# A change to a kernel

A Trainium2 kernel in raw Bass. Each change is traced through the code before it is run; then its result is given, and at the end why.

## The inputs

The reference program's inputs, by name, type and shape:

~~~text
x: float32 [3125, 64]
src: int32 [100000]
dst: int32 [100000]
edge_attr_128: float32 [100000, 128]
edge_attr_64: float32 [100000, 64]
edge_type_32: int32 [100000]
L0_gnn_relation_weight: float32 [32, 64, 64]
L0_gnn_res_w1: float32 [64, 64]
L0_gnn_res_w2: float32 [64, 64]
L2_gnn_W_f: float32 [256, 64]
L2_gnn_b_f: float32 [64]
L2_gnn_W_s: float32 [256, 64]
L2_gnn_b_s: float32 [64]
L3_gnn_W1l: float32 [64, 320]
L3_gnn_b1l: float32 [320]
L3_gnn_W1r: float32 [64, 320]
L3_gnn_b1r: float32 [320]
L3_gnn_att1: float32 [5, 64]
L3_gnn_bias1: float32 [64]
L3_gnn_W2l: float32 [64, 320]
L3_gnn_b2l: float32 [320]
L3_gnn_W2r: float32 [64, 320]
L3_gnn_b2r: float32 [320]
L3_gnn_att2: float32 [5, 64]
L3_gnn_bias2: float32 [64]
L3_gnn_Wfc: float32 [64, 64]
L3_gnn_bfc: float32 [64]
~~~

## The kernel

This version passes the check below. Parts that the changes do not touch are left out, as marked.

~~~python
from contextlib import ExitStack, contextmanager
import concourse.bass as bass
from concourse import mybir
P = 128
N, D = 3125, 64
E = 100000
R = 32
H = 5
HD = H * D
DE = 128
NB = N // 125
NR = P * NB
# ... lines 13 to 17 left out
K = 28
NCH = J // K
CE = 128
CH = EP // CE
# ... lines 22 to 25 left out
NT = 57
S = NT * TS
SP = 95
SQ = S // SP
assert S >= CH + N // WD + 1 and SP * SQ == S and NB % WD == 0
EG = 4
CW = P * EG
NC = EP // CW
WN = NB
NWIN = N // WN
WC = WN * H
LP, LQ = 108, 3
LS = LP * LQ
U = 6
FP = 16
assert LS >= NC + NWIN + 1 and LS % (2 * U) == 0 and NC % 2 == 0
WR = 42
# ... lines 43 to 45 left out
KC = 12
# ... lines 47 to 50 left out
CR, CQ = 112, J // 112
PN, BP = 4, 8
NP = 1568
assert NP >= J + N // PN + 1 and NP % (BP * NCH) == 0 and NP % CR == 0 and PN * R == P
assert CR * CQ == J and NK * KC == JX and NK % 2 == 0 and 3 * WR <= P and XC >= NWR and XC <= CR
# ... lines 56 to 61 left out
class Chain:
    def __init__(self, eng, sem):
        self.eng, self.sem, self.n, self.turn = eng, sem, 0, None
    def count(self):
        return self.n if self.turn is None else self.turn + self.n
# ... lines 67 to 70 left out
    def wait(self, at=None):
        self.eng.wait_ge(self.sem, self.count() if at is None else at)
# ... lines 73 to 75 left out
    def begin(self, i, each):
        self.before, self.each, self.turn = self.n, each, i * each
    def end(self, turns):
        assert self.n - self.before == self.each, (self.n - self.before, self.each)
        self.n = self.before + self.each * turns
        self.turn = None
class Space:
# ... lines 83 to 87 left out
    def ps(self, name, shape, dt=f32):
        return self.ctx.enter_context(self.nc.psum_tensor(self.own(name), shape, dt))
# ... lines 90 to 110 left out
def setup(nc, g, a):
# ... lines 112 to 122 left out
    with phase(nc) as s:
# ... lines 124 to 129 left out
        psR = s.ps("psR", [P, 2, 256])
        loaded = s.sem("loaded")
        cleared = s.sem("cleared")
        made = s.sem("made")
# ... lines 134 to 200 left out
def gather_columns(pool, table, width, index, stage, buf, c, i, k, done, staged):
    c.link(pool.tensor_copy(stage[:, k, :], index[:, bass.ds((i * 2 + k) * K, K)]))
    pool.sem_inc(staged, 1)
    for j in range(K):
        pool.indirect_dma_start(buf[:, k, j, 0:width] if width == buf.shape[3] else buf[:, k, j, D:2 * D], None,
                                table, bass.IndirectOffsetOnAxis(stage[:, k, j:j + 1], 0)).then_inc(done[k], 16)
def first_tables(nc, g, a):
    g.hpST, g.same = g.pairs.sb("hpST", [P, J], i32), g.pairs.sb("same", [P, NP])
    g.pair_rel, g.pair_base = g.pairs.sb("pair_rel", [1, NP], i32), g.pairs.sb("pair_base", [1, NP // BP], i32)
    g.last_pair = g.pairs.sb("last_pair", [1, J], i32)
    g.colsT, g.iotaB = g.hot.sb("colsT", [P, 2, S], bf16), g.hot.sb("iotaB", [P, P], bf16)
    PT = NP // CR
    with phase(nc) as t:
# ... lines 214 to 216 left out
        psT, psH = t.ps("psT", [D, 2, 512]), t.ps("psH", [P, 2, 1024])
# ... lines 218 to 224 left out
        last, last_i = t.sb("last", [CR, CQ]), t.sb("last_i", [CR, CQ], i32)
        upto, pair_i, pair = t.sb("upto", [CR, J]), t.sb("pair_i", [CR, PT + 1], i32), t.sb("pair", [CR, PT + 1])
        column, same = t.sb("column", [CR, PT + 1]), t.sb("same_p", [CR, PT])
# ... lines 228 to 237 left out
        win, begin = t.sb("win", [P, CH]), t.sb("begin", [P, CH])
# ... lines 239 to 241 left out
        before = t.sb("before", [P, max(SQ, PT) + 1, CH], bf16)
# ... lines 243 to 246 left out
        psX = t.ps("psX", [P, 2, 512])
        loaded, made, dve, cols, wide, spread, cols_turned, taken, rows_in, grouped, group_out = (
            t.sem(n) for n in ("loaded", "made", "dve", "cols", "wide", "spread", "cols_turned", "taken", "rows_in",
                               "grouped", "group_out"))
        got_rows, got_keys = t.pool_sem(g, 0), t.pool_sem(g, 1)
        chunks_of = lambda ap: ap.rearrange("(p q e) -> p q e", p=CR, e=CE)
        with nc.Block() as block:
            @block.sync
            def _(sp):
# ... lines 256 to 271 left out
                sp.dma_start(g.pair_same.rearrange("(p t) -> p t", p=CR), same[:, :]).then_inc(place_out, 16)
                sp.dma_start(g.pair_group.rearrange("(p t) -> p t", p=CR), pgroup_i[:, :]).then_inc(place_out, 16)
                sp.wait_ge(place_out, 32)
                sp.dma_start(g.same[:, :], g.pair_same.partition_broadcast(P)).then_inc(place_in, 16)
                sp.dma_start(g.pair_rel[:, :], g.pair_group.rearrange("(o n) -> o n", o=1)).then_inc(place_in, 16)
# ... lines 277 to 310 left out
            def _(pe):
                for b in range(NB):
# ... lines 313 to 317 left out
                    for h in range(2):
                        if b >= 1:
                            pe.wait_ge(half_out[h], b)
                        for q in range(2):
                            end = pe.matmul(psH[:, h, q * 512:(q + 1) * 512], xT[:, b % 2, :],
                                            w[:, (2 * h + q) * 512:(2 * h + q + 1) * 512], start=True, stop=True)
                        end.then_inc(half_made[h], 1)
                    if b == 1:
                        pe.wait_ge(wide, 1)
                        for q in range(7):
                            at = (q % 4) * (CH // 7)
                            end = pe.matmul(psX[:, q // 4, at:at + CH // 7], ones[0:CH // 7, :], diag[:, q, :],
                                            start=True, stop=True)
                        end.then_inc(spread, 1)
                pe.wait_ge(hidden, 1)
                pe.wait_ge(cols, 1)
                for q in range(CQ):
                    end = pe.transpose(psX[:, q // 4, (q % 4) * CR:(q % 4 + 1) * CR], hps[:, q, :], g.ident[0:CR, 0:CR])
                end.then_inc(turned, 1)
# ... lines 337 to 374 left out
            def _(v):
# ... lines 376 to 382 left out
                c.mark(v.tensor_copy(begin[:, :], chunk_i[:, :, :].rearrange("p q c -> p (q c)")))
# ... lines 384 to 404 left out
                c.link(v.tensor_tensor(begin[:, :], begin[:, :], win[:, :], ALU.add))
                def chunks(out, bounds, at, rows, n):
                    c.link(v.tensor_tensor(before[0:rows, 0:n, :], bounds[0:rows, :].unsqueeze(1).to_broadcast([rows, n, CH]),
                                           at[:, :].unsqueeze(2).to_broadcast([rows, n, CH]), ALU.is_le))
                    c.link(v.tensor_reduce(out[:, :], before[0:rows, 0:n, :], X, ALU.add))
                    c.link(v.tensor_scalar(out[:, :], out[:, :], -1.0, None, ALU.add))
                chunks(chG, begin, stepG, SP, SQ)
# ... lines 412 to 415 left out
                c.link(v.tensor_tensor(before[0:CR, 0:PT + 1, :], upto[:, :].unsqueeze(1).to_broadcast([CR, PT + 1, J]),
                                       pair[:, :].unsqueeze(2).to_broadcast([CR, PT + 1, J]), ALU.is_lt))
                c.link(v.tensor_reduce(column[:, :], before[0:CR, 0:PT + 1, :], X, ALU.add))
                c.link(v.tensor_scalar(column[:, :], column[:, :], float(J - 1), None, ALU.min))
                c.mark(v.tensor_copy(column_i[:, :], column[:, 1:PT + 1]))
                c.mark(v.tensor_tensor(same[:, :], column[:, 1:PT + 1], column[:, 0:PT], ALU.is_equal))
# ... lines 422 to 424 left out
                chunks(chR, begin, stepR, SP, SQ + 1)
# ... lines 426 to 446 left out
                c.link(v.tensor_copy(g.pair_base[:, :], g.pair_rel[:, 0:NP:BP]))
                rel = g.pair_rel[:, :].rearrange("o (b i) -> o b i", i=BP)
                c.mark(v.tensor_tensor(rel, rel, g.pair_base[:, :].unsqueeze(2).to_broadcast([1, NP // BP, BP]), ALU.subtract))
# ... lines 450 to 454 left out
                for q in range(CQ):
                    c.mark(v.tensor_copy(g.hpST[:, q:J:CQ], psX[:, q // 4, (q % 4) * CR:(q % 4 + 1) * CR]))
                c.wait()
                v.sem_inc(hidden_out, 1)
                for q in range(SQ):
                    v.wait_ge(cols_turned, q + 1)
                    v.tensor_copy(g.colsT[:, 0, q * SP:(q + 1) * SP], psX[:, q % 2, 0:SP])
                    v.tensor_copy(g.colsT[:, 1, q * SP:(q + 1) * SP], psX[:, q % 2, P:P + SP]).then_inc(taken, 1)
                v.wait_ge(taken, SQ)
# ... lines 464 to 470 stand in the diff
        self.hot = s.sb("hot", [P, 2, 2 * TS, P], bf16)
        self.tile = s.sb("tile", [P, 2, NB, TC], bf16)
        self.ps, self.iota = s.ps("psA", [P, self.RING, 512]), s.ps("ps_iota", [P, P])
        self.hot_made, self.hot_used, self.stored = (
            [s.sem(f"{n}{k}") for k in range(2)] for n in ("hot_made", "hot_used", "tile_stored"))
        self.counted, self.moved = s.sem("counted"), s.sem("moved")
    def one_hots(self, c, v, tile, k, turn):
        v.wait_ge(self.hot_used[k], turn + 1)
        at = bass.ds(tile * TS, TS) if not isinstance(tile, int) else slice(tile * TS, (tile + 1) * TS)
        c.link(v.tensor_copy(self.cols[:, k], self.g.colsT[:, :, at]))
        v.tensor_tensor(self.hot[:, k], self.cols[:, k].rearrange("p n s -> p (n s)").unsqueeze(2).to_broadcast([P, 2 * TS, P]),
                        self.iota[:, :].unsqueeze(1).to_broadcast([P, 2 * TS, P]), ALU.is_equal).then_inc(self.hot_made[k], 1)
# ... lines 483 to 487 left out
    def products(self, pe, before, r, n, turn):
        NG, GS, k = self.NG, self.GS, r % 2
        if n == 0:
            pe.wait_ge(self.hot_made[k], turn + 1)
        pe.wait_ge(self.moved, before * NG + n + 1)
        for j in range(min(GS, TS - n * GS)):
            st = n * GS + j
            last = pe.matmul(self.ps[:, (r * NG + n) % self.RING, j * TC:(j + 1) * TC], self.hot[:, k, st, :],
                             self.hot[:, k, TS + st, 0:TC], start=True, stop=True)
        last.then_inc(self.counted, 1)
        if n == NG - 1:
            pe.wait_ge(self.counted, before * NG + NG)
            pe.sem_inc(self.hot_used[k], 1)
    def act_begin(self, act):
        act.sem_inc(self.moved, self.RING)
        for k in range(2):
            act.sem_inc(self.stored[k], 16)
    def move(self, act, before, r, n, turn):
# ... lines 506 to 508 left out
        act.wait_ge(self.counted, before * self.NG + n + 1)
        act.activation(self.tile[:, k, :, n * self.GS * WD:(n * self.GS + m) * WD],
                       self.ps[:, (r * self.NG + n) % self.RING, 0:m * TC].rearrange("p (s a) -> p a s", a=NB),
                       ACT.Copy).then_inc(self.moved, 1)
    def store(self, sp, before, k):
        sp.wait_ge(self.moved, before * self.NG + (self.NG + self.RING))
        at = bass.ds(before * P, P) if not isinstance(before, int) else slice(before * P, (before + 1) * P)
        sp.dma_start(self.g.adj[at, :], self.tile[:, k].rearrange("p a c -> p (a c)")).then_inc(self.stored[k], 16)
    def sp_end(self, sp):
        sp.wait_ge(self.stored[0], ((NT + 1) // 2 + 1) * 16)
        sp.wait_ge(self.stored[1], (NT // 2 + 1) * 16)
def relation_rows(nc, g, a):
    M = NP // BP // NCH
    PC, W = M * BP, BP * CE
    LAST = NCH // 2 - 1
    TB = 4
    assert M * BP * NCH == NP and 2 * Tiles.NG == 2 * M and TB * (NCH // 2) == NT - 1
    with phase(nc) as s:
        stage, rows = s.sb("stage_i", [P, 2, K], i32), s.sb("rows_s", [P, 2, K, 2 * D])
        locs, near = s.sb("pair_loc", [P, 2, PC * CE], bf16), s.sb("near", [P, 2, W], bf16)
# ... lines 529 to 535 stand in the diff
        dve_c, copied, staged, numbered, laned, told = (
            s.sem(n) for n in ("dve_c", "copied", "staged", "numbered", "laned", "told"))
        paired, neared, hot_ready, chained = (s.sem(n) for n in ("paired", "neared", "hot_ready", "chained"))
        tiles = Tiles(nc, g, s)
        batch = lambda i, n: i * (2 * M) + n
        blocks = g.hpx[0:NR * R, :].rearrange("(n r) c -> r n c", r=PN * R)
        with nc.Block() as block:
            @block.sync
            def _(sp):
                for k in range(2):
                    sp.sem_inc(run_out[k], 16)
                def load_locs(x, k):
# ... lines 548 to 554 stand in the diff
                        x = i * 2 + k
                        base = nc.values_load_multi_w_load_instructions(
                            g.pair_base[0:1, bass.ds(x * M, M)], engines=[mybir.EngineType.SP], min_val=0, max_val=NR // PN - BP,
                            skip_runtime_bounds_check_because="bounded where the table is made")[1]
                        for m in range(M):
                            n = k * M + m
                            sp.wait_ge(paired, batch(i, n) + 1)
                            sp.dma_start(window[:, n % 2], blocks[:, bass.ds(base[m], BP), 0:D]).then_inc(window_in[n % 2], 16)
                            if m == 2:
                                if not (last and k == 1):
                                    sp.wait_ge(hot_ready, x * M + 1)
                                    load_locs(x + 1, 1 - k)
                                if not (first and k == 0):
                                    tiles.store(sp, i * TB + (2 * k - 1), 1)
                            if m == 4 and not (first and k == 0):
                                store_runs(x - 1, 1 - k)
                            if m == 6:
                                tiles.store(sp, i * TB + 2 * k, 0)
                load_locs(0, 0)
                turn(0, True, False)
                with sp.Fori(1, LAST) as i:
                    turn(i, False, False)
                turn(LAST, False, True)
                tiles.store(sp, NT - 2, 1)
                store_runs(NCH - 1, 1)
                tiles.store(sp, NT - 1, 0)
                tiles.sp_end(sp)
                for k in range(2):
                    sp.wait_ge(run_out[k], (NCH // 2 + 1) * 16)
            @block.gpsimd
            def _(pool):
                c = Chain(pool, copied)
                pool.iota(lane_i[:, :], pattern=[[1, 1]], base=0, channel_multiplier=-1).then_inc(numbered, 1)
                with pool.Fori(0, NCH // 2) as i:
                    c.begin(i, 2)
                    for k in range(2):
                        pool.wait_ge(t_out[k], i * 16 + 16)
                        pool.wait_ge(x_out[k], i * 16 + 16)
                        gather_columns(pool, g.hpx, 2 * D, g.hpST, stage, rows, c, i, k, got, staged)
                c.end(NCH // 2)
            @block.tensor
            def _(pe):
                tiles.pe_begin(pe)
                pe.sem_inc(paired, 2)
                with pe.Fori(0, NCH // 2) as i:
                    for n in range(2 * M):
                        k, m = divmod(n, M)
                        rel = nc.values_load_multi_w_load_instructions(
                            g.pair_rel[0:1, bass.ds(batch(i, n) * BP, BP)], engines=[mybir.EngineType.PE], min_val=0, max_val=BP - 1,
                            skip_runtime_bounds_check_because="bounded where the table is made")[1]
                        pe.wait_ge(window_in[n % 2], i * (16 * M) + (n // 2 + 1) * 16)
# ... lines 606 to 612 stand in the diff
                        for at in (2 * m, 2 * m + 1):
                            r, part = 2 * k + at // Tiles.NG, at % Tiles.NG
                            tiles.products(pe, i * TB + r, r, part, i * (TB // 2) + r // 2)
                for part in range(Tiles.NG):
                    tiles.products(pe, NT - 1, 0, part, NT // 2)
            @block.scalar
            def _(act):
                for k in range(2):
                    act.sem_inc(t_out[k], 16)
                    act.sem_inc(x_out[k], 16)
                tiles.act_begin(act)
                act.wait_ge(laned, 1)
                def pair_hots(i, n):
                    k, m = divmod(n, M)
                    if m == 0:
                        act.wait_ge(locs_in[k], i * 16 + 16)
                    act.wait_ge(paired, batch(i, n) + 1)
                    act.activation(near[:, n % 2, :], locs[:, k, m * W:(m + 1) * W], ACT.Abs, bias=lane[:, 0:1]).then_inc(neared, 1)
                    act.wait_ge(neared, batch(i, n) + 1)
                    act.activation(hot[:, n % 2, :], near[:, n % 2, :], ACT.Relu, bias=1.0, scale=-1.0).then_inc(hot_ready, 1)
                def turn(i, last):
                    for n in range(2 * M):
                        k, m = divmod(n, M)
                        if n + 1 < 2 * M:
# ... lines 637 to 639 left out
                        for at in (2 * m, 2 * m + 1):
                            r, part = 2 * k + at // Tiles.NG, at % Tiles.NG
                            tiles.move(act, i * TB + r, r, part, i * (TB // 2) + r // 2)
                        if m == M - 1:
# ... lines 644 to 649 left out
                pair_hots(0, 0)
                with act.Fori(0, LAST) as i:
                    turn(i, False)
                turn(LAST, True)
                for part in range(Tiles.NG):
                    tiles.move(act, NT - 1, 0, part, NT // 2)
                for k in range(2):
                    act.wait_ge(t_out[k], (NCH // 2 + 1) * 16)
                    act.wait_ge(x_out[k], (NCH // 2 + 1) * 16)
# ... lines 659 to 665 stand in the diff
                tiles.dve_begin(c, v)
                tiles.one_hots(c, v, 0, 0, 0)
                def runs(i, n):
                    k, m = divmod(n, M)
                    if m == 0:
                        v.tensor_copy(same[:, k, :], g.same[:, bass.ds((i * 2 + k) * PC, PC)]).then_inc(told, 1)
                        v.wait_ge(told, i * 2 + k + 1)
                        v.wait_ge(run_out[k], i * 16 + 16)
# ... lines 674 to 682 stand in the diff
                    c.begin(i, TB)
                    c.turn = i * TB + before
                    c.n = 0
                    for n in range(2 * M):
                        k, m = divmod(n, M)
                        runs(i, n)
                        if m == 1:
                            tiles.one_hots(c, v, i * TB + (2 * k + 1), 1, i * (TB // 2) + k)
                        if m == 5:
                            tiles.one_hots(c, v, i * TB + (2 * k + 2), 0, i * (TB // 2) + (k + 1))
                    c.n += before
                c.end(NCH // 2)
def relation_scores(nc, g):
    B, HK = 4, K // 2
    TURNS = NCH // B
    with phase(nc) as s:
        dst_z, ef, t = (s.sb(n, [P, B, K, D]) for n in ("dst_z", "ef", "t_z"))
        sc, sj, rows = s.sb("sc", [P, B, K]), s.sb("sj", [P, J]), s.sb("score_r", [CR, CQ, CE])
        psS = s.ps("psS", [P, 2, 512])
        hotP, hotB = s.sb("hotP", [P, 2, K, P], bf16), s.sb("hotB", [P, 2, K, NB], bf16)
        cols, w = s.sb("cols", [P, 2, 2, K], bf16), s.sb("w", [P, 10, NB])
        dstF, dstP, dstB = s.sb("dstF", [P, J]), s.sb("dstP", [P, J]), s.sb("dstB", [P, J])
        iotaI, iotaB = s.sb("iotaI", [P, P], i32), s.sb("iotaB", [P, P], bf16)
        nodeI, nodeF = s.sb("nodeI", [P, NB], i32), s.sb("nodeF", [P, NB])
        ones, lower, zero = s.sb("ones", [P, P]), s.sb("lower", [P, P]), s.sb("zero", [P, P], bf16)
        psC, psE = s.ps("psC", [P, 512]), s.ps("psE", [P, 512])
        hot, counted = ([s.sem(f"{n}{k}") for k in range(2)] for n in ("hot", "counted"))
        made, dve, degrees, total, before, sq, sqd = (
            s.sem(n) for n in ("made", "dve", "degrees", "total", "before", "sq", "sqd"))
# ... lines 712 to 715 left out
        def load_dst(eng, engine, x, k, lo):
            at = nc.values_load_multi_w_load_instructions(
                g.last_pair[0:1, bass.ds(x * K + lo, HK)], engines=[engine], min_val=0, max_val=NP - 1,
                skip_runtime_bounds_check_because="bounded where the table is made")[1]
# ... lines 720 to 722 left out
        with nc.Block() as block:
            @block.sync
            def _(sp):
                with sp.Fori(0, TURNS) as i:
                    for k in range(B):
# ... lines 728 to 732 left out
                        load_dst(sp, mybir.EngineType.SP, x, k, 0)
# ... lines 734 to 749 left out
            def _(act):
                for k in range(B):
                    load_dst(act, mybir.EngineType.Activation, k, k, HK)
                def turn(i, last):
                    for k in range(B):
# ... lines 755 to 757 left out
                        if not last:
                            load_dst(act, mybir.EngineType.Activation, x + B, k, HK)
                with act.Fori(0, TURNS - 1) as i:
# ... lines 761 to 765 left out
            def _(v):
# ... lines 767 to 776 left out
                def count(i, k):
# ... lines 778 to 781 left out
                    v.tensor_tensor(hotP[:, h], cols[:, h, 0, :].unsqueeze(2).to_broadcast([P, K, P]),
                                    iotaB[:, :].unsqueeze(1).to_broadcast([P, K, P]), ALU.is_equal).then_inc(hot[h], 1)
                    v.tensor_tensor(hotB[:, h], cols[:, h, 1, :].unsqueeze(2).to_broadcast([P, K, NB]),
                                    iotaB[:, 0:NB].unsqueeze(1).to_broadcast([P, K, NB]), ALU.is_equal).then_inc(hot[h], 1)
# ... lines 786 to 808 left out
                with v.Fori(0, TURNS - 1) as i:
                    c.begin(i, 2 * B)
# ... lines 811 to 814 left out
                c.end(TURNS - 1)
                turn(TURNS - 1, True)
                for h in range(2):
                    v.wait_ge(turned, h + 1)
                    lo, hi = (0, 4) if h == 0 else (4, CQ)
                    end = v.tensor_copy(rows[:, lo:hi, :], psS[0:CR, h, 0:(hi - lo) * CE].rearrange("r (q e) -> r q e", e=CE))
                end.then_inc(moved, 1)
                deg, cum, tot, start, has = (w[:, n, :] for n in range(5))
                t1, q, cross, end, t2 = (w[:, n, :] for n in range(5, 10))
# ... lines 824 to 833 left out
                v.wait_ge(before, 1)
                c.link(v.tensor_copy(tot[:, 1:2], psE[:, 0:1]))
                c.link(v.tensor_scalar(end, cum, tot[:, 1:2], -1.0, ALU.add, ALU.add))
                c.mark(v.tensor_scalar(g.nothas[:, :], has, -1.0, 1.0, ALU.mult, ALU.add))
                c.link(v.scalar_tensor_tensor(start, deg, -1.0, end, ALU.mult, ALU.add))
                c.link(v.tensor_scalar(start, start, 1.0, None, ALU.add))
                c.link(v.tensor_scalar(q, end, 1.0 / J, -(0.5 - 0.5 / J), ALU.mult, ALU.add))
# ... lines 841 to 845 left out
                c.link(v.tensor_scalar(t2, end, -float(EP), None, ALU.add))
# ... lines 847 to 858 left out
            def _(pe):
# ... lines 860 to 863 left out
                with pe.Fori(0, NCH // 2) as i:
                    for h in range(2):
                        pe.wait_ge(hot[h], i * 2 + 2)
# ... lines 867 to 872 left out
                pe.wait_ge(scored, NCH)
                for q in range(CQ):
                    end = pe.transpose(psS[0:CR, q // 4, (q % 4) * CE:(q % 4 + 1) * CE], sj[:, q * CR:(q + 1) * CR], g.ident[:, :])
                    if q in (3, CQ - 1):
                        end.then_inc(turned, 1)
                pe.wait_ge(made, 5)
                pe.wait_ge(total, 1)
                pe.matmul(psE[:, 0:1], lower[:, :], w[:, 2, 0:1], start=True, stop=True).then_inc(before, 1)
def carry_over(nc, g, s, heads, first, last, out, combine):
# ... lines 882 to 885 left out
    ps = s.ps("ps_carry", [P, 2, P])
    pt = s.ps("ps_carried", [P, 2, D])
    ready, turned, scanned, back, chain = (s.sem(f"carry_{n}") for n in ("ready", "turned", "scanned", "back", "chain"))
    with nc.Block() as block:
        @block.vector
        def _(v):
# ... lines 892 to 901 left out
            v.tensor_tensor_scan(left[0:heads, 1:P + 1], flag[0:heads, 0, :], ps[0:heads, 0, :], neutral, op, combine)
            v.tensor_tensor_scan(right[0:heads, 0:P][:, ::-1], flag[0:heads, 1, ::-1], ps[0:heads, 1, ::-1], neutral,
# ... lines 904 to 907 left out
        def _(pe):
            pe.transpose(ps[0:heads, 0, :], last, g.ident[:, :])
            pe.transpose(ps[0:heads, 1, :], first, g.ident[:, :]).then_inc(turned, 1)
# ... lines 911 to 913 left out
def softmax(nc, g, heads, selfs=None):
    for stage, combine in (("max", ALU.max), ("sum", ALU.add)):
        with phase(nc) as s:
# ... lines 917 to 939 left out
            with nc.Block() as block:
                @block.vector
                def _(v):
                    c = Chain(v, chain)
                    c.n = (3 if stage == "max" else 0) + 5 * heads
                    if stage == "max":
# ... lines 946 to 949 left out
                        if selfs is not None:
# ... lines 951 to 954 left out
                    else:
# ... lines 956 to 959 left out
                        if selfs is not None:
# ... lines 961 to 963 left out
                        if selfs is not None:
                            c.mark(v.tensor_tensor(selfs, selfs, total[:, :, :], ALU.mult))
                        c.link(v.tensor_tensor(g.score[:, 0:heads, :], g.score[:, 0:heads, :], total[:, :, :], ALU.mult))
                if stage == "max":
                    @block.scalar
                    def _(act):
                        act.wait_ge(shifted, 1)
                        if selfs is not None:
                            act.activation(selfs, selfs, ACT.Exp).then_inc(exped, 1)
                        act.activation(g.score[:, 0:heads, :], g.score[:, 0:heads, :], ACT.Exp).then_inc(exped, 1)
def scan_columns(v, out, data, prev, cont, first, last):
    for f in range(first, last):
        end = v.tensor_tensor_scan(out[:, :, f], cont, data[:, :, f], prev[:, f:f + 1], ALU.mult, ALU.add)
    return end
class Sums:
    def __init__(self, g, s, queue_sems):
        self.g = g
        self.msg, self.sums = (s.sb(n, [P, 2, D, K]) for n in ("msg", "sums"))
        self.flags = s.ps("flags", [P, 512])
# ... lines 983 to 1014 left out
    def store_all(self, eng):
        for k in range(2):
            eng.sem_inc(self.free[k], 1)
        with eng.Fori(0, NCH // 2) as i:
# ... lines 1019 to 1022 left out
def weighted_sums(nc, g):
    with phase(nc) as s:
        rows, ws = s.sb("rows", [P, 2, K, D]), s.sb("ws", [P, 2, K])
        sums = Sums(g, s, [s.pool_sem(g, k) for k in range(2)])
        flags = s.ps("flags_w", [P, 2, 512])
# ... lines 1028 to 1030 left out
        with nc.Block() as block:
            @block.sync
            def _(sp):
                with sp.Fori(0, NCH // 2) as i:
# ... lines 1035 to 1040 left out
            def _(v):
# ... lines 1042 to 1069 left out
                before = c.n
                with v.Fori(0, NCH // 2 - 1) as i:
                    c.begin(i, 8)
                    c.turn = i * 8 + before
                    c.n = 0
                    turn(i, False)
                    c.n += before
                c.end(NCH // 2 - 1)
                turn(NCH // 2 - 1, True)
                sums.dve_end(c, v)
            @block.scalar
            def _(act):
# ... lines 1082 to 1102 left out
                with act.Fori(0, NCH // 2 - 1) as i:
                    turn(i, False)
                turn(NCH // 2 - 1, True)
# ... lines 1106 to 1110 left out
class NodeSums:
    def __init__(self, nc, g, s, out):
        self.g, self.out = g, out
        self.part, self.carried = s.sb("part", [P, NB, D]), s.sb("carried", [P, 2, D])
# ... lines 1115 to 1122 left out
    def carries(self, pool):
        pool.wait_ge(self.kept, 16)
        for b in range(NB):
            pool.indirect_dma_start(self.part[:, b, :], None, self.g.carry,
                                    bass.IndirectOffsetOnAxis(self.g.idxCar[:, b:b + 1], 0)).then_inc(self.got_c, 16)
    def add(self, v):
        v.wait_ge(self.got_e, 16 * NB)
        v.wait_ge(self.got_c, 16 * NB)
        v.tensor_tensor(self.out[:, :, :], self.out[:, :, :], self.part[:, :, :], ALU.add).then_inc(self.chain, 1)
# ... lines 1132 to 1150 left out
def sums_and_tables(nc, g, a, out):
    with phase(nc) as s:
        sums = NodeSums(nc, g, s, out)
        ps1, ps5 = s.ps("ps1", [P, 512]), s.ps("ps5", [P, 5, 512])
# ... lines 1155 to 1182 left out
def node_linear(nc, g, srcs, weights, out):
    with phase(nc) as s:
        S, nout = len(srcs), out.shape[3]
        kin = srcs[0].shape[2]
        xT = s.sb("xT", [kin, 2, S, P])
        psT = s.ps("psT", [kin, 2, 512])
        psZ = s.ps("psZ", [P, 2, 512])
        turned, ready, made, evac = (s.sem(n) for n in ("turned", "ready", "made", "evac"))
# ... lines 1191 to 1218 left out
def layernorm(v, c, data, tmp, stat, var_ready, std_ready, at=1):
# ... lines 1220 to 1229 left out
def root(act, stat, var_ready, std_ready, at=1):
    act.wait_ge(var_ready, at)
    act.activation(stat[:, 2, :], stat[:, 1, :], ACT.Sqrt).then_inc(std_ready, 1)
def relation_output(nc, g, a, nbh):
    with phase(nc) as s:
# ... lines 1235 to 1238 left out
        ps = s.ps("psw", [D, 2, D])
        loaded, turned, chain, var_ready, std_ready = (s.sem(n) for n in ("loaded", "wturned", "chain", "var", "std"))
        with nc.Block() as block:
# ... lines 1242 to 1246 left out
            def _(pe):
                pe.wait_ge(loaded, 32)
                for n in range(2):
                    last = pe.transpose(ps[:, n, :], wr[:, n, :], g.ident[0:D, 0:D])
                last.then_inc(turned, 1)
            @block.vector
            def _(v):
# ... lines 1254 to 1257 left out
                c.link(v.tensor_copy(wT[:, :, :], ps[:, :, :]))
# ... lines 1259 to 1273 left out
class StepJoins:
    def __init__(self, g, t, joins, dinv2):
        self.g, self.joins, self.dinv2 = g, joins, dinv2
        self.group, self.own = t.sb("group_b", [TC, NT, TS]), t.sb("group_own", [TC, NT])
        self.diff_i, self.row_i = t.sb("diff_i", [TC, TC], i32), t.sb("row_i", [TC, 1], i32)
        self.diff, self.fifth, self.row = t.sb("diff", [TC, TC]), t.sb("fifth", [TC, TC]), t.sb("row_f", [TC, 1])
        self.later, self.last = t.sb("later", [TC, TC]), t.sb("last", [TC, TC])
        self.mine, self.equal, self.cross = t.sb("mine", [TC, TS]), t.sb("equal", [TC, NT, TS]), t.sb("cross", [TC, NT, TS])
        self.loaded, self.made, self.dve = t.sem("groups_in"), t.sem("joins_made"), t.sem("joins_dve")
# ... lines 1283 to 1288 left out
    def vector(self, v):
        group, own, diff, fifth, row = self.group, self.own, self.diff, self.fifth, self.row
        later, last, mine, equal, cross = self.later, self.last, self.mine, self.equal, self.cross
# ... lines 1292 to 1304 left out
        c.link(v.tensor_tensor(equal[:, :, :], group[:, :, :], mine[:, :].unsqueeze(1).to_broadcast([TC, NT, TS]), ALU.mult))
        c.link(v.tensor_reduce(own[:, :], equal[:, :, :], X, ALU.add))
        c.mark(v.tensor_tensor(equal[:, :, :], group[:, :, :], own[:, :].unsqueeze(2).to_broadcast([TC, NT, TS]), ALU.is_equal))
        c.mark(v.memset(cross[:, 0, :], 0.0))
        c.link(v.tensor_tensor(cross[:, 1:NT, :], group[:, 1:NT, :],
                               own[:, 0:NT - 1].unsqueeze(2).to_broadcast([TC, NT - 1, TS]), ALU.is_equal))
        for a in range(WD):
            for n, flags, mask in ((0, equal, later), (1, cross, last)):
                c.mark(v.tensor_tensor(self.joins[:, :, n, a:TC:WD], flags[:, :, :],
                                       mask[:, a:TC:WD].unsqueeze(1).to_broadcast([TC, NT, TS]), ALU.mult))
        c.wait()
def propagate(nc, g, y, joins, scale, final):
    B = 3
    with phase(nc) as s:
# ... lines 1319 to 1321 left out
        psY, psR = s.ps("psY", [P, B, 512]), s.ps("psR", [P, B, 512])
# ... lines 1323 to 1327 left out
        with nc.Block() as block:
            @block.sync
            def _(sp):
                with sp.Fori(0, NT // B) as i:
# ... lines 1332 to 1336 left out
            def _(pe):
# ... lines 1338 to 1359 left out
                with pe.Fori(1, NT // B) as i:
# ... lines 1361 to 1366 left out
                join(NT // B - 1, 2)
            @block.vector
            def _(v):
# ... lines 1370 to 1382 left out
                with v.Fori(0, NT // B) as i:
# ... lines 1384 to 1392 left out
            def _(act):
# ... lines 1394 to 1399 left out
                with act.Fori(0, NT // B) as i:
# ... lines 1401 to 1409 left out
            def _(pool):
                for k in range(B):
                    pool.wait_ge(stored[k], (NT // B + 1) * 16)
# ... lines 1413 to 1417 left out
def add_norm(nc, g, terms, first=None):
    with phase(nc) as s:
        tmp, stat = s.sb("tmp", [P, NB, D]), s.sb("stat", [P, 3, NB])
        chain, var_ready, std_ready = s.sem("chain"), s.sem("var"), s.sem("std")
        with nc.Block() as block:
            @block.vector
            def _(v):
                c = Chain(v, chain)
                if first is not None:
# ... lines 1427 to 1433 left out
def put_nodes(nc, g, h):
    with phase(nc) as s:
        put, sent, got = s.sem("put"), s.pool_sem(g, 0), s.pool_sem(g, 1)
        with nc.Block() as block:
            @block.sync
            def _(sp):
                sp.dma_start(g.table.rearrange("(p b) d -> p b d", b=NB), h[:, :, :]).then_inc(put, 16)
            @block.gpsimd
            def _(pool):
# ... lines 1443 to 1446 left out
                pool.indirect_dma_start(g.row_start[:, :], None, g.table,
# ... lines 1448 to 1472 left out
def gated_convolution(nc, g, a):
    G = 4
    NG = K // G
    SPR = 4
    with phase(nc) as s:
# ... lines 1478 to 1491 left out
        both = s.sb("both", [P, 2, K, 2 * D])
# ... lines 1493 to 1496 left out
        gate, core = s.sb("gate", [P, 4, G, D]), s.ps("core", [P, 2, G, D])
        sums = Sums(g, s, [s.sem(f"stored{k}") for k in range(2)])
        cont_row = sums.flags[:, FP * K:FP * K + K]
        psB, psZ = s.ps("psB", [P, 2, G, P]), s.ps("psZ", [P, 4, G, P])
# ... lines 1501 to 1504 left out
        turned, both_out, made, logs, low, sig, chained, multiplied = (
            s.sem(n) for n in ("turned", "both_out", "made", "logs", "low", "sig", "chained", "multiplied"))
        grp = lambda i, k, n: i * (2 * NG) + (k * NG + n + 1)
        ahead = 2 * NG
        with nc.Block() as block:
            @block.sync
            def _(sp):
# ... lines 1512 to 1536 left out
                with sp.Fori(0, NCH // 2 - 1) as i:
                    turn(i, False)
                turn(NCH // 2 - 1, True)
            @block.gpsimd
            def _(pool):
                c = Chain(pool, pool_c)
                with pool.Fori(0, NCH // 2) as i:
                    c.begin(i, 2)
                    for k in range(2):
                        pool.wait_ge(turned, grp(i, k, NG - 1))
                        gather_columns(pool, g.table, D, g.srcI, stage, both, c, i, k, got, staged)
                c.end(NCH // 2)
            @block.tensor
            def _(pe):
# ... lines 1551 to 1553 left out
                with pe.Fori(0, NCH // 2) as i:
                    for n in range(2 * NG + 1):
                        if n < 2 * NG:
                            k, m = divmod(n, NG)
# ... lines 1558 to 1564 left out
                        if n >= 1:
                            q = n - 1
                            k, m = divmod(q, NG)
# ... lines 1568 to 1581 left out
            def _(act):
# ... lines 1583 to 1587 left out
                def turn(i, first):
                    for n in range(2 * NG + 2):
# ... lines 1590 to 1600 left out
                        if 1 <= n <= 2 * NG:
# ... lines 1602 to 1605 left out
                            act.activation(la[:, q % 4], psZ[:, q % 4], ACT.Abs).then_inc(chained, 1)
                            act.wait_ge(chained, i * (4 * NG) + 2 * q + 1)
                            act.activation(la[:, q % 4], la[:, q % 4], ACT.Exp, scale=-1.0).then_inc(chained, 1)
                            act.wait_ge(chained, i * (4 * NG) + 2 * q + 2)
# ... lines 1610 to 1615 left out
                with act.Fori(1, NCH // 2) as i:
                    turn(i, False)
                sums.turn(act, NCH // 2 - 1, 1)
                sums.store(act, NCH // 2 - 1, 1)
                act.wait_ge(sums.stored[1], (NCH // 2 + 1) * 16)
            @block.vector
            def _(v):
# ... lines 1623 to 1628 left out
                def spread_starts(i, k, part, parts):
                    if part == 0:
# ... lines 1631 to 1633 left out
                    end = scan_columns(v, both[:, k], starts[:, k], both[:, 1 - k, K - 1, 0:D], cont_row,
                                       D * part // parts, D * (part + 1) // parts)
# ... lines 1636 to 1667 left out
                before = c.n
# ... lines 1669 to 1712 left out
def window_steps(g, a, t, psW, psT):
    first_i, first = t.sb("wfirst_i", [NC // 2, 2], i32), t.sb("wfirst", [NC // 2, 2])
    ones, iotaI = t.sb("wones", [P, P]), t.sb("wiotaI", [P, WN], i32)
    diag, begin = t.sb("wdiag", [NC // 2, 2, NC // 2]), t.sb("wbegin", [P, NC])
    chunk_i, step_i = t.sb("wchunk_i", [P, 2, NC // 2], i32), t.sb("wstep_i", [LP, LQ], i32)
    before = t.sb("wbefore", [LP, LQ, NC], bf16)
    step, ch, chI = t.sb("wstep", [LP, LQ]), t.sb("wch", [LP, LQ]), t.sb("wchI", [LP, 2, LQ], i32)
    raw, loc = t.sb("wraw", [LP, LQ, CW], i32), t.sb("wloc", [LP, LQ, CW])
    loaded, made, dve, spread, wide, chosen, rows_in, ready, turned, kept, back = (
        t.sem(n) for n in ("loaded", "made", "dve", "spread", "wide", "chosen", "rows_in", "ready", "turned", "kept", "back"))
# ... lines 1723 to 1795 left out
def edge_tables(g, a, t, psP, psT):
# ... lines 1797 to 1805 left out
    part = t.sb("epart", [P, 1])
# ... lines 1807 to 1811 left out
    made, dve, src_in, dst_in, summed, totals = (t.sem(n) for n in ("made", "dve", "src_in", "dst_in", "summed", "totals"))
# ... lines 1813 to 1848 left out
    def tensor(pe):
        pe.wait_ge(made, 4)
        pe.wait_ge(totals, 1)
        pe.matmul(psP[0:CR, 0:1], lower[:, :], tot[:, :], start=True, stop=True).then_inc(summed, 1)
# ... lines 1853 to 1926 left out
def gat_edges(nc, g, h, selfs):
    G = 2
    NG = KC // G
    XK = (NB + 3) // 2
    with phase(nc) as s:
# ... lines 1932 to 1934 left out
        locs, hot = s.sb("locs", [3 * WR, 2, KC * CE], bf16), s.sb("hot_t", [3 * WR, 2, KC * CE], bf16)
# ... lines 1936 to 1944 left out
        hot_made, made, added, prod, scored, neared = (s.sem(n) for n in ("hot_made", "made", "added", "prod", "scored", "neared"))
# ... lines 1946 to 1950 left out
        pick = lambda at: nc.values_load_multi_w_load_instructions(
            g.firsts[0:1, bass.ds(at, KC)], engines=[mybir.EngineType.PE], min_val=0, max_val=NWR - 1,
            skip_runtime_bounds_check_because="clamped where the table is made")[1]
        node3 = g.xr3.rearrange("(p b q) c -> p b (q c)", b=NB, q=3)
        whole = NR // WR
        with nc.Block() as block:
# ... lines 1957 to 2045 left out
            def _(act):
# ... lines 2047 to 2064 left out
                with act.Fori(0, NK // 2) as i:
                    for k in range(2):
# ... lines 2067 to 2071 left out
                        act.activation(hot[:, k, :], near[:, :], ACT.Relu, bias=1.0, scale=-1.0).then_inc(hot_made, 1)
            @block.vector
            def _(v):
# ... lines 2075 to 2116 left out
                before = c.n
# ... lines 2118 to 2227 left out
def gat_sums(nc, g, acc, peak):
    with phase(nc) as s:
        xs, aw = s.sb("xs", [P, 2, U, EG, 80]), s.sb("aw", [P, 2, U, EG * H])
        hot, A = s.sb("hotw", [P, 2, U * EG, WN], bf16), s.sb("A", [P, 2, U * EG, WC])
        ps = s.ps("ps_steps", [P, 2, 2, 512])
# ... lines 2233 to 2238 left out
        pick = lambda engine, n, at: nc.values_load_multi_w_load_instructions(
            g.steps[0:1, n, bass.ds(at, U)], engines=[engine], min_val=0, max_val=NC - 1 if n == 0 else NWIN * WC,
            skip_runtime_bounds_check_because="clamped where the table is made")[1]
        with nc.Block() as block:
# ... lines 2243 to 2285 left out
            def _(v):
# ... lines 2287 to 2316 left out
                before = c.n
# ... lines 2318 to 2331 left out
def gat_output(nc, g, acc, peak, selfs, out):
    with phase(nc) as s:
        den, w = s.sb("den", [P, NB, H]), s.sb("w_node", [P, 4, NB, H])
        prod, part = s.sb("prod", [P, 2, 2, HD]), s.sb("part", [P, NB, D])
        xl = s.sb("xl", [P, NB, ZH])
        xl_in = [s.sem(f"xl_in{n}") for n in range(NB // 5)]
        ps = s.ps("ps_out", [P, 4, 512])
        turned, cleared, chain, ready, exped, made, weighed = (
            s.sem(n) for n in ("den_in", "cleared", "chain", "ready", "exped", "made", "weighed"))
# ... lines 2341 to 2424 left out
    g.table = scratch("table", (NR, D))
# ... lines 2426 to 2535 left out
~~~

## The check

Each version is built for the chip and then run in the instruction-level simulator with its race detector on. The run must end, and the outputs must be finite and agree with the reference within bounds. A version can fail by a data race, a semaphore race, a deadlock, NaN or inf, wrong values, a read of memory that it has not written, or a refusal by the build. The simulator fills memory that was never written with NaN and refuses most reads of bytes that still belong to an earlier tile.

## Change 1, to the kernel above

~~~diff
--- before.py
+++ after.py
@@ -464,7 +464,7 @@
 class Tiles:
     GS = 4
     NG = (TS + GS - 1) // GS
-    RING = 4
+    RING = 2
     def __init__(self, nc, g, s):
         self.nc, self.g = nc, g
         self.cols = s.sb("cols", [P, 2, 2, TS], bf16)
@@ -529,7 +529,8 @@
         hot, window = s.sb("pair_hot", [P, 2, W]), s.sb("window", [P, 2, BP, D])
         run, same = s.sb("pair_run", [P, 2, PC, D]), s.sb("same_c", [P, 2, PC])
         lane_i, lane = s.sb("lane_i", [P, 1], i32), s.sb("lane", [P, 1])
-        psP = s.ps("psP", [P, 2, BP * D])
+        AHEAD = 4
+        psP = s.ps("psP", [P, AHEAD, BP * D])
         got = [s.pool_sem(g, k) for k in range(2)]
         two = lambda name: [s.sem(f"{name}{k}") for k in range(2)]
         locs_in, window_in, run_out, t_out, x_out = (two(n) for n in ("locs_in", "window_in", "run_out", "t_out", "x_out"))
@@ -548,7 +549,7 @@
                     sp.dma_start(locs[:, k, :], g.pair_locs.rearrange("p e -> (p e)")[bass.ds(x * (PC * CE), PC * CE)].partition_broadcast(P)
                                  ).then_inc(locs_in[k], 16)
                 def store_runs(x, k):
-                    sp.wait_ge(chained, x * PC + (PC + 17))
+                    sp.wait_ge(chained, x * PC + (PC + AHEAD * BP + 1))
                     sp.dma_start(g.dst_runs[:, bass.ds(x * PC, PC), :], run[:, k]).then_inc(run_out[k], 16)
                 def turn(i, first, last):
                     for k in range(2):
@@ -606,7 +607,7 @@
                         pe.wait_ge(hot_ready, batch(i, n) + 1)
                         pe.wait_ge(chained, batch(i, n) * BP + 9)
                         for j in range(BP):
-                            last = pe.matmul(psP[:, n % 2, j * D:(j + 1) * D], hot[:, n % 2, j * CE:(j + 1) * CE],
+                            last = pe.matmul(psP[:, n % AHEAD, j * D:(j + 1) * D], hot[:, n % 2, j * CE:(j + 1) * CE],
                                              window[:, n % 2, bass.ds(rel[j], 1), :].rearrange("p o c -> p (o c)"),
                                              start=True, stop=True)
                         last.then_inc(paired, 1)
@@ -659,7 +660,7 @@
             @block.vector
             def _(v):
                 c = Chain(v, dve_c)
-                v.sem_inc(chained, 16)
+                v.sem_inc(chained, AHEAD * BP)
                 v.wait_ge(numbered, 1)
                 v.tensor_copy(lane[:, :], lane_i[:, :]).then_inc(laned, 1)
                 v.memset(run[:, 1, PC - 1, :], 0.0).then_inc(chained, 1)
@@ -674,9 +675,9 @@
                     v.wait_ge(paired, batch(i, n) + 3)
                     for j in range(BP):
                         at = m * BP + j
-                        v.wait_ge(chained, batch(i, n) * BP + (j + 17))
+                        v.wait_ge(chained, batch(i, n) * BP + (AHEAD * BP + 1 + j))
                         v.scalar_tensor_tensor(run[:, k, at, :], run[:, k, at - 1, :] if at else run[:, 1 - k, PC - 1, :],
-                                               same[:, k, at:at + 1], psP[:, n % 2, j * D:(j + 1) * D], ALU.mult,
+                                               same[:, k, at:at + 1], psP[:, n % AHEAD, j * D:(j + 1) * D], ALU.mult,
                                                ALU.add).then_inc(chained, 1)
                 before = c.n
                 with v.Fori(0, NCH // 2) as i:
~~~

### Trace

1. The diff by hunk.
 - Hunk 1: `RING` goes from 4 to 2. It sizes `psA` and sets the `moved` prefill, the store's `moved` threshold and the index `(r * NG + n) % RING`.
 - Hunk 2: `AHEAD = 4`, and `psP` goes from `[P, 2, BP * D]` to `[P, AHEAD, BP * D]`.
 - Hunk 3: `store_runs` waits on `chained` at `x * PC + (PC + AHEAD * BP + 1)`.
 - Hunk 4: the pair matmul writes `psP[:, n % AHEAD, ...]`. Its wait `batch(i, n) * BP + 9` is unchanged.
 - Hunk 5: the prefill of `chained` goes from 16 to `AHEAD * BP` = 32.
 - Hunk 6: the DVE threshold becomes `batch * BP + (33 + j)`, and its read becomes `psP[:, n % AHEAD, ...]`.

2. Numbers. 3125 // 125 gives NB = 25. `CR * CQ == J` with CR = 112, and K = 28 divides J. The 100000 edges over 128 lanes need at least 782 columns, and `NP >= J + N // PN + 1` with NP = 1568 gives J <= 786, so J = 784 and NCH = 28. Then M = 1568 / 8 / 28 = 7, PC = 56, NG = 7 (the assert `2 * Tiles.NG == 2 * M`), and one trip of the loop holds 2 * M = 14 batches. PE's and DVE's loops make 14 trips.

3. PSUM space. One `psP` slot is 8 * 64 * 4 = 2048 bytes, exactly one bank. Before: 2 for `psP`, 4 for `psA`, and `ps_iota` at 512 bytes. After: 4, 2 and the same `ps_iota`. The sum stays within eight banks, and each matmul output of 64 columns stays in one bank.

4. Does RING = 2 keep its rotation over trips? A trip has TB * NG = 28 groups, and 28 % 2 = 0, so the static index `(r * NG + n) % 2` matches the global group parity. The last tile begins at group 56 * 7 = 392, which is even, with r = 0. PE waits `moved >= before * NG + n + 1`; with 2 prefilled, group q needs q - 1 groups moved, i.e. groups 0..q-2. That is the previous user of its slot. The store threshold `NG + RING` after `before * NG` means the whole tile is moved. Closed.

5. Can RING = 2 deadlock? PE at batch n emits the pair matmuls, then groups 2n and 2n+1. Group 2n needs group 2n-2 moved. ScalarE moves 2n-2 in its turn for batch n-1. The printed `pair_hots(n)` waits `paired >= n + 1`, with 2 prefilled, so batches up to n-2 done; that precedes any group in question. No cycle shows; lines 637 to 639, which place the next `pair_hots`, are left out.

6. Thresholds of `chained`. Prefill 32 plus one memset gives 33. After DVE consumes c full batches it stands at 33 + 8c. DVE batch b, step j waits 8b + 33 + j: exactly its own preceding step. `store_runs` for x = 0 waits 56 + 33 = 89 = 33 + 8 * 7: chunk 0 done. Both agree with the prefill.

7. PE threshold. Batch b waits 8b + 9 = 33 + 8(b - 3). So b - 3 batches are consumed, namely 0..b-4. For a ring of 4 addressed by the global batch number that is exactly right, since the previous user would be b - 4. The constant 9 is therefore fine arithmetically. Is the slot addressed by the global batch?

8. The slot is `n % AHEAD`, with n the Python index 0..13 inside `pe.Fori`, not `batch(i, n)`. Trip 0: n = 0..13 gives slots 0,1,2,3,0,1,2,3,0,1,2,3,0,1. Trip 1 restarts at n = 0 in slot 0. 14 % 4 = 2, so the rotation breaks at the loop edge; under `n % 2` it did not, since 14 is even. Batch 12 used slot 0, and batch 14 (i = 1, n = 0) uses slot 0 again. Batch 13 used slot 1, and batch 15 uses slot 1.

9. Batch 14 waits `chained >= 14 * 8 + 9` = 121 = 33 + 88: eleven batches consumed, 0..10. Batch 12 need not have been read. DVE reads batch 12 with `psP[:, n % AHEAD, ...]` on slot 0 after `paired >= 12 + 3`, which needs only batch 12's matmuls. So the read by DVE and the `start=True` write by PE for batch 14 are unordered on this semaphore. Batch 15 waits 129, twelve batches consumed, and batch 13 may be unread.

10. Does some other path order them? Candidates on PE before batch 14's pair matmuls:
 - `window_in` comes from SP, which waits `paired`, i.e. PE itself. SP's `store_runs(x - 1, 1 - k)` at batch 11 needs chunk 0 consumed, batches 0..6 only.
 - `hot_ready` comes from ScalarE, whose printed waits before its end are on `laned`, `paired`, `neared`, `locs_in` and `counted`; none counts DVE work on batch 12.
 - `products` waits `hot_made[k]` only at part 0. Up to batch 13 the newest such wait is for r = 3, part 0 at `at` = 7, batch 10. Its `one_hots` is issued by DVE after `runs(0, 8)`, so it shows DVE past batch 8 at best.
 - `one_hots` for the next tile comes after `runs(i, 12)`, but PE waits for it in the `products` call of batch 14, after batch 14's pair matmuls are already issued.
 None orders batch 12's reads before batch 14's write.

11. For batch 15 against 13: the `hot_made[0]` wait in batch 14 shows DVE past `runs(0, 12)` and nothing of batch 13. That pair is unordered as well. Lines 644 to 649 on ScalarE are left out; the printed end waits on `t_out` and `x_out` suggest row copying, and no printed line there ties to `chained`.

12. Consequence. The Trainium skill's page on PSUM says two engines on one bank and quadrant at once raise a collision, and that the bank must be guarded by semaphores. Here PE may write the bank that DVE is reading or has yet to read. If DVE lags, batch 12's pair values are replaced by batch 14's, giving wrong sums; but the missing order exists on every schedule, whatever the timing.

13. Remaining places. `AHEAD` is bound before the nested functions that use it. The DVE operands keep their shapes: one `psP` input, the others SBUF. The initial `memset` of `run[:, 1, PC - 1]` still brings `chained` to 33 before step 0 of batch 0. The `hot` and `window` buffers keep `n % 2`, matching 14 per trip.

14. Weighing: space, thresholds and the smaller tile ring hold. The four-slot ring indexed by the trip-local n, with 14 batches per trip, reuses slots 0 and 1 two batches apart at each loop edge while the wait only covers four apart. The forecast is a data race in PSUM on `psP` between PE and VectorE at the start of the second trip; wrong values would be only its timing-dependent sequel.

Verdict before the run: it fails with a data race (chance of passing: 4 in 100).

### Result

The version failed with a data race.

~~~text
PsumBankConflict: PSUM bank conflict (core 0): PE WRITE(psP) and the earlier DVE READ(psP) both use PSUM bank 0, partitions 0-31, and nothing orders them: the earlier instruction is DVE instruction #227 and engine PE is only synchronized with DVE instructions through #211.
Prior Instruction I-4519 : DVE TensorScalarPtr wait:S[chained]>=R[DVE_tmp_4516] out=[dt.float32@pair_run_set+6592:[[7168, 128], [1, 64]]] in=[dt.float32@pair_run_set+6528:[[7168, 128], [1, 64]], dt.float32@same_c_set+103:[[112, 128], [1, 1]], dt.float32@psP_set+448:[[2048, 128], [1, 64]]] op0=AluOpType.mult reverse0=False op1=AluOpType.add reverse1=False apply_transpose=False is_tensor_scalar_addr=False is_scalar_tensor_tensor=True is_tensor_tensor_scan=False negate_second_output=False  update:S[chained]++1
Current Instruction I-1965 :  PE Matmult out=[dt.float32@psP_set:[[2048, 128], [1, 64]]] in=[dt.float32@window_set:R[PE_tmp_1963][[1024, 128], [1, 64]], dt.float32@pair_hot_set:[[2048, 128], [1, 128]]] start_tensor_calc=True stop_tensor_calc=True tile_size=(128, 128) tile_position=(0, 0) 
~~~

## Trying a fix

Steps 8 to 10 found it. In the DVE READ line, pair_run_set+6592 is batch 12's eighth step and psP_set+448 is slot 0; instructions #211 and #227 are two batches apart. PE's wait at n below 2 must count two more batches, so 25 replaces 9 there.

~~~diff
--- before.py
+++ after.py
@@ -606,5 +606,5 @@
                         pe.wait_ge(window_in[n % 2], i * (16 * M) + (n // 2 + 1) * 16)
                         pe.wait_ge(hot_ready, batch(i, n) + 1)
-                        pe.wait_ge(chained, batch(i, n) * BP + 9)
+                        pe.wait_ge(chained, batch(i, n) * BP + (25 if n < 2 else 9))
                         for j in range(BP):
                             last = pe.matmul(psP[:, n % AHEAD, j * D:(j + 1) * D], hot[:, n % 2, j * CE:(j + 1) * CE],
~~~

At n = 0 the wait for batch 14 becomes 137 = 33 + 8 * 13, so batches 0 to 12 are read; batch 15 waits 145, which adds batch 13. Every other slot keeps its distance of at least four. In the first trip 25 and 33 are met by the prefill and memset. The stricter wait is the unchanged kernel's two-batch distance, so no cycle appears. Left-out ScalarE lines with RING = 2 are the remaining risk. Chance of passing: 90 in 100.

The patched version passed the check.

The pass confirms that the bank conflict is gone and that `RING = 2` ends without deadlock in the simulator; the patched version was not run on a chip. No run tested the `n = 1` half alone. The patch cures the fault. It gives up the four-batch lead at n = 0 and 1. "must count two more batches" is too strong: a slot index carried on across trips, in PE's and VectorE's lines, would do with 9 kept.

## Why change 1 failed

A wait on a count protects a ring slot only if it covers the last batch that used that slot, across the loop edge too. The rule follows from `n % AHEAD`, whose `n` restarts on every trip, and from the message's bank conflict. Before the change 14 % 2 = 0 kept reuse two batches apart, which the wait covered. By the Trainium skill's PSUM page, a chip does not arbitrate: overlapping access raises `PSUM_COLLISION` and corrupts reads, and a late DVE read would get batch 14's values (not run).

The trace in hindsight. The trace's forecast of a data race was right. Steps 8 and 9 decided it, and they hold. The message bears out step 10's search for another ordering path. The second pair, in step 11, has the same cause; the patched version orders it with the same wait, though no run reported it. Steps 5 and 11 touched left-out ScalarE lines. The pass with `RING = 2` kept settles step 5's deadlock doubt in the simulator, and the message settles step 11's doubt for the batch 12 pair. The late-read overwrite in step 12 is not run.

To carry over. When a buffer ring is deepened inside a hardware loop but indexed by the unrolled index of one trip, check that the accesses per trip are a multiple of the new depth, or compare the reuse distance across the loop edge with what the semaphore threshold covers.
